# Fourier time features, attention and a top-two expert layer

A Trainium2 kernel in raw Bass, and a series of changes to it. Each change is traced through the code, then its result is given.

The vector and scalar engines first turn the ids into harmonic features, which are written to `feat_dram` and fetched back one batch pair at a time. Each compute engine then runs a `body` of 64 slots per pair: PE computes scores into four PSUM banks, the scalar engine takes exponentials, the vector engine takes maxima and low-order parts, and gpsimd scales weights and normalises. The same slots carry `prep` for the next pair through `r_bank`, and `ffn` and `ffn_out` for the previous pair through `f_bank` and `r_bank`. Buffers such as `h`, `kh`, `v` and `m` have two halves chosen by pair parity. Counting semaphores order the engines.

## The kernel

This version passes the check below.

~~~python
import math
from contextlib import ExitStack
import numpy as np
import concourse.bass as bass
from concourse import mybir
B, S, C = 16, 512, 64
HEADS, KD = 8, 64
NE = 6
EP = NE // 2
HARM, PERIODS = 3, (7.0, 24.0, 12.0, 1.0)
FD = 2 * HARM * len(PERIODS)
FR = FD + 1
PAIRS = B // 2
TOK = 2 * S
HP = 2 * HEADS
HH = HP // 2
SLOTS = 4 * HP
PV_AT, MT_AT, TURN_AT = 13, 19, 22
GROUPS = 4
GCOL = B * S // GROUPS
LN_EPS = 1e-5
SCORE_SCALE = float(np.float32(1.0) / np.sqrt(KD // HEADS).astype(np.float32))
LAYOUT, WIDTH = {}, 0
for _name, _w in (("wv", 128), ("rw1", 128), ("e1", EP * 128), ("fourier", 7), ("wq", HEADS * 128),
                  ("wk", 128), ("wo", 4 * C), ("w1", 128), ("wres", 128), ("w2", C), ("gamma", C),
                  ("beta", C), ("rw2", NE), ("rb1", 1), ("e1b", EP), ("e2", EP * 128), ("e2b", EP),
                  ("e3", EP * 128), ("e3b", NE * C), ("ident", 128), ("rank", NE)):
    LAYOUT[_name] = (WIDTH, WIDTH + _w)
    WIDTH += _w
SPLIT = LAYOUT["e1"][1]
EARLY = LAYOUT["wq"][0]
P_H1, P_TOK, P_LNA, P_LNA2, P_LNB, P_LNB2 = (0, 2), (4, 6), 7, 10, 18, 21
P_T, P_V = (25, 27), (29, 31)
F_FIN, F_LN, F_LN2, F_T, F_R, F_L = 16, 17, 21, (25, 27), (29, 31), 33
F_GATE = 35
F_H1 = {(0, 0): 35, (0, 1): 36, (0, 2): 38, (1, 0): 43, (1, 1): 45, (1, 2): 46}
F_H2 = {(0, 0): 39, (0, 1): 41, (0, 2): 42, (1, 0): 48, (1, 1): 49, (1, 2): 51}
F_Y = (44, 46, 48, 50, 53, 55, 57, 59)
def tower(nc, ids, consts, out):
    F32, F32R, I32 = mybir.dt.float32, mybir.dt.float32r, mybir.dt.int32
    ALU, ACT, AX = mybir.AluOpType, mybir.ActivationFunctionType, mybir.AxisListType
    feat_dram = nc.dram_tensor("feat_scratch", (GROUPS, FR, GCOL), F32, kind="Internal").ap()
    ctx = ExitStack()
    with ctx:
        def sb(name, shape, dt=F32):
            return ctx.enter_context(nc.sbuf_tensor(name, shape, dt))
        def pb(name):
            return ctx.enter_context(nc.psum_tensor(name, [128, 512], F32))
        def sem(name):
            return ctx.enter_context(nc.semaphore(name))
        cst = sb("cst", [128, WIDTH])
        def k(name):
            return cst[:, LAYOUT[name][0]:LAYOUT[name][1]]
        wsp = sb("wsp", [128, SPLIT], F32R)
        qk = sb("qk", [128, HEADS, 128], F32R)
        per_turn = sb("per_turn", [128, 1])
        power = sb("power", [128, 8])
        feat = sb("feat", [128, TOK])
        h1t = sb("h1t", [128, TOK])
        tok = sb("tok", [128, 8, 128])
        xc = [sb(f"xc{n}", [128, 8, C]) for n in range(3)]
        sq = [sb(f"sq{n}", [128, 8, C]) for n in range(3)]
        st = [sb(f"st{n}", [128, 5, 8]) for n in range(3)]
        h = sb("h", [128, 2, 8, C])
        xn = sb("xn", [128, 8, 2, C])
        kh = sb("kh", [128, 2, 2, S], F32R)
        kl = sb("kl", [128, 2, 2, S], F32R)
        v = sb("v", [128, 2, 2, 4, C])
        g = sb("g", [128, 2, S], F32R)
        p = sb("p", [128, 16, S])
        nmax = sb("nmax", [128, 16])
        z = sb("z", [128, 2, 8])
        rz = sb("rz", [128, 2, 8])
        woz = sb("woz", [128, 2, 8, C])
        mt = sb("mt", [128, S])
        m = sb("m", [128, 2, 2, 4, HEADS, C])
        flat = m[:, :, :, :, :, :].rearrange("q a b j n c -> q (a b j n c)")
        ang, turns, ids_sb = (flat[:, n * GCOL:(n + 1) * GCOL] for n in range(3))
        ids_sb = ids_sb.bitcast(I32)
        hatt = sb("hatt", [128, 8, C])
        x2 = sb("x2", [128, 8, 2, C])
        xh = sb("xh", [128, TOK], F32R)
        xl = sb("xl", [128, TOK], F32R)
        rh = sb("rh", [128, TOK])
        gt = sb("gt", [128, 9, 8, NE])
        gs = sb("gs", [128, 10, 8])
        e1t = sb("e1t", [128, EP, S])
        e2t = sb("e2t", [128, EP, TOK])
        y = sb("y", [128, 2, NE, C])
        ys = sb("ys", [128, 2, 4, C])
        o = sb("o", [128, 8, C])
        s_bank = [pb(f"s_bank{n}") for n in range(4)]
        m_bank, g_bank, r_bank, f_bank = pb("m_bank"), pb("g_bank"), pb("r_bank"), pb("f_bank")
        (load_ids, load_cst, load_cst2, stored, feat_in, feat_zero) = [
            sem(x) for x in ("load_ids", "load_cst", "load_cst2", "stored", "feat_in", "feat_zero")]
        (inverse, power_set, angle, sine, feats, wsplit, qk_ps, qk_hi, qk_lo) = [
            sem(x) for x in ("inverse", "power_set", "angle", "sine", "feats", "wsplit", "qk_ps", "qk_hi", "qk_lo")]
        (score, maxed, expd, rzd, wozd, pvd, mtd, turned_ps, mevd, gps, ghi, glo) = [
            sem(x) for x in ("score", "maxed", "expd", "rzd", "wozd", "pvd", "mtd", "turned_ps", "mevd", "gps", "ghi", "glo")]
        (h1_ps, h1_sb, tok_ps, tok_sb, h_sb, t_ps, kh_sb, kl_sb, v_ps, v_sb) = [
            sem(x) for x in ("h1_ps", "h1_sb", "tok_ps", "tok_sb", "h_sb", "t_ps", "kh_sb", "kl_sb", "v_ps", "v_sb")]
        ln_dve = [sem(f"ln_dve{n}") for n in range(3)]
        ln_pool = [sem(f"ln_pool{n}") for n in range(3)]
        (fin_ps, hatt_sb, x2t_ps, xh_sb, xl_sb, rh_ps, rh_sb, l_ps, gate, gate_act) = [
            sem(x) for x in ("fin_ps", "hatt_sb", "x2t_ps", "xh_sb", "xl_sb", "rh_ps", "rh_sb", "l_ps", "gate", "gate_act")]
        (e1_ps, e1_sb, e2_ps, e2_sb, y_ps, y_sb, y_pool, gated) = [
            sem(x) for x in ("e1_ps", "e1_sb", "e2_ps", "e2_sb", "y_ps", "y_sb", "y_pool", "gated")]
        LN_DVE, LN_POOL = 4, (6, 5, 5)
        GATE = 22
        def wait(eng, s, value):
            if isinstance(value, int) and value <= 0:
                return
            eng.wait_ge(s, value)
        block = ctx.enter_context(nc.Block())
        @block.sync
        def _(sp):
            sp.dma_start(ids_sb[:, :], ids).then_inc(load_ids, 16)
            sp.dma_start(cst[:, 0:EARLY], consts[:, 0:EARLY]).then_inc(load_cst, 16)
            sp.dma_start(cst[:, EARLY:], consts[:, EARLY:]).then_inc(load_cst2, 16)
            sp.wait_ge(feats, 1)
            for q in range(GROUPS):
                sp.dma_start(feat_dram[q, :, :], ang[32 * q:32 * q + FR, :]).then_inc(stored, 16)
            sp.wait_ge(stored, 16 * GROUPS)
            sp.wait_ge(feat_zero, 1)
            def fetch(i, grp, half):
                wait(sp, tok_ps, 2 * i)
                sp.dma_start(feat[0:FR, :], feat_dram[grp, :, half * TOK:(half + 1) * TOK]).then_inc(feat_in, 16)
            def store(i):
                sp.wait_ge(y_pool, 40 * i + 40)
                for b2 in range(2):
                    dst = out[2 * i + b2, :, :].rearrange("(h d) c -> d h c", d=KD)
                    sp.dma_start(dst, o[64 * b2:64 * b2 + 64, :, :]).then_inc(stored, 16)
            fetch(0, 0, 0)
            fetch(1, 0, 1)
            fetch(2, 1, 0)
            with sp.Fori(1, PAIRS - 3, 2) as i:
                fetch(i + 2, (i + 1) // 2, 1)
                store(i - 1)
                fetch(i + 3, (i + 3) // 2, 0)
                store(i)
            fetch(PAIRS - 1, GROUPS - 1, 1)
            for n in range(PAIRS - 4, PAIRS):
                store(n)
            sp.wait_ge(stored, 16 * GROUPS + 32 * PAIRS)
        @block.tensor
        def _(pe):
            wsl = {"wv": wsp[:, LAYOUT["wv"][0]:LAYOUT["wv"][1]],
                   "rw1": wsp[:, LAYOUT["rw1"][0]:LAYOUT["rw1"][1]],
                   "e1": wsp[:, LAYOUT["e1"][0]:LAYOUT["e1"][1]]}
            def both(dst, weights, high, low):
                pe.matmul(dst, weights, high, start=True, stop=False)
                return pe.matmul(dst, weights, low, start=False, stop=True)
            def scores(i, par, c):
                n, mm = c // 4, c % 4
                if mm == 0:
                    pe.wait_ge(glo, HP * i + n + 1)
                wait(pe, expd, SLOTS * i + c - 3)
                both(s_bank[mm][:, :], g[:, n % 2, mm * 128:(mm + 1) * 128],
                     kh[:, par, n // HEADS, :], kl[:, par, n // HEADS, :]).then_inc(score, 1)
            def queries(i, par, n):
                wait(pe, glo, HP * i + n)
                if n % 2 == 1:
                    wait(pe, mevd, HH * i + (n - 5) // 2)
                if n == 0:
                    wait(pe, kl_sb, 4 * i + 4)
                both(g_bank[:, :], qk[:, n % HEADS, :], kh[:, par, n // HEADS, :],
                     kl[:, par, n // HEADS, :]).then_inc(gps, 1)
            def pv(i, a, mm):
                if mm == 0:
                    pe.wait_ge(wozd, 2 * (HH * i + a) + 2)
                    wait(pe, mtd, HH * i + a)
                for hh in range(2):
                    last = pe.matmul(m_bank[64 * hh:64 * hh + 64, :], woz[:, a % 2, 4 * hh + mm, :],
                                     p[:, 8 * (a % 2) + 4 * hh + mm, :], start=(mm == 0), stop=(mm == 3))
                last.then_inc(pvd, 1)
            def turn(i, a, latest):
                pe.wait_ge(mtd, HH * i + a + 1)
                pe.wait_ge(glo, latest)
                for jj in range(4):
                    last = pe.transpose(g_bank[:, jj * 128:(jj + 1) * 128], mt[:, jj * 128:(jj + 1) * 128], k("ident"))
                last.then_inc(turned_ps, 1)
            def prep(kk, par, slot):
                for c in range(2):
                    if slot == P_H1[c]:
                        if c == 0:
                            pe.wait_ge(feat_in, 16 * kk + 16)
                        else:
                            pe.wait_ge(h1_sb, 2 * kk + 1)
                        pe.matmul(r_bank[:, :], k("w1"), feat[:, c * S:(c + 1) * S], start=True,
                                  stop=True).then_inc(h1_ps, 1)
                    if slot == P_TOK[c]:
                        pe.wait_ge(h1_sb, 2 * kk + 2)
                        if c:
                            pe.wait_ge(tok_sb, 2 * kk + 1)
                        for t in range(4):
                            cols = slice((4 * c + t) * 128, (4 * c + t + 1) * 128)
                            pe.matmul(r_bank[:, t * 128:(t + 1) * 128], feat[:, cols], k("wres"), start=True,
                                      stop=False, skip_group_check=True)
                            last = pe.matmul(r_bank[:, t * 128:t * 128 + C], h1t[:, cols], k("w2"), start=False,
                                             stop=True, skip_group_check=True)
                        last.then_inc(tok_ps, 1)
                    if slot == P_T[c]:
                        if c == 0:
                            pe.wait_ge(ln_pool[1], 5 * kk + 5)
                        else:
                            pe.wait_ge(kl_sb, 4 * kk + 2)
                        for t in range(4):
                            src = xn[:, 4 * c + t, :, :].rearrange("q a c -> q (a c)")
                            last = pe.transpose(r_bank[:, t * 128:(t + 1) * 128], src, k("ident"))
                        last.then_inc(t_ps, 1)
                    if slot == P_V[c]:
                        if c == 0:
                            pe.wait_ge(kl_sb, 4 * kk + 4)
                        else:
                            pe.wait_ge(v_sb, 4 * kk + 2)
                        def by_value_row(x):
                            return x[:, par, c, :].rearrange("q (a b) -> q b a", a=8)
                        both(r_bank[:, :], wsl["wv"], by_value_row(kh), by_value_row(kl)).then_inc(v_ps, 1)
            def ffn(i, par, slot):
                if slot == F_FIN:
                    pe.wait_ge(mevd, HH * i + HH)
                    for jj in range(4):
                        for b2 in range(2):
                            last = pe.matmul(f_bank[64 * b2:64 * b2 + 64, :], v[:, par, b2, jj, :],
                                             m[:, par, b2, jj, :, :], start=(jj == 0), stop=(jj == 3))
                    last.then_inc(fin_ps, 1)
                for c in range(2):
                    if slot == F_T[c]:
                        if c == 0:
                            pe.wait_ge(ln_pool[2], 5 * i + 5)
                        else:
                            pe.wait_ge(xl_sb, 2 * i + 1)
                        for t in range(4):
                            src = x2[:, 4 * c + t, :, :].rearrange("q a c -> q (a c)")
                            last = pe.transpose(f_bank[:, t * 128:(t + 1) * 128], src, k("ident"))
                        last.then_inc(x2t_ps, 1)
                    if slot == F_R[c]:
                        pe.wait_ge(xl_sb, 2 * i + 2)
                        if c:
                            pe.wait_ge(rh_sb, 2 * i + 1)
                        both(f_bank[:, :], wsl["rw1"], xh[:, c * S:(c + 1) * S],
                             xl[:, c * S:(c + 1) * S]).then_inc(rh_ps, 1)
                if slot == F_L:
                    pe.wait_ge(rh_sb, 2 * i + 2)
                    for t in range(8):
                        last = pe.matmul(f_bank[:, t * NE:(t + 1) * NE], rh[:, t * 128:(t + 1) * 128], k("rw2"),
                                         start=True, stop=True)
                    last.then_inc(l_ps, 1)
                for c in range(2):
                    for e in range(EP):
                        if slot == F_H1[c, e]:
                            if c == 0 and e == 0:
                                pe.wait_ge(gate, GATE * i + 2)
                            elif e:
                                pe.wait_ge(e1_sb, 6 * i + 3 * c + e)
                            else:
                                pe.wait_ge(e2_sb, 6 * i + 3)
                            both(f_bank[:, :], wsl["e1"][:, e * 128:(e + 1) * 128], xh[:, c * S:(c + 1) * S],
                                 xl[:, c * S:(c + 1) * S]).then_inc(e1_ps, 1)
                        if slot == F_H2[c, e]:
                            if e == 0:
                                pe.wait_ge(e1_sb, 6 * i + 3 * c + 3)
                            else:
                                pe.wait_ge(e2_sb, 6 * i + 3 * c + e)
                            pe.matmul(f_bank[:, :], k("e2")[:, e * 128:(e + 1) * 128], e1t[:, e, :], start=True,
                                      stop=True).then_inc(e2_ps, 1)
            def ffn_out(i, slot, prepped):
                for t in range(8):
                    if slot == F_Y[t]:
                        if t == 0:
                            if prepped:
                                pe.wait_ge(v_sb, 4 * (i + 2) + 4)
                            else:
                                wait(pe, y_sb, 8 * i)
                        else:
                            pe.wait_ge(y_sb, 8 * i + t)
                        if t % 4 == 0:
                            pe.wait_ge(e2_sb, 6 * i + 3 * (t // 4) + 3)
                        for e in range(EP):
                            last = pe.matmul(r_bank[:, e * 128:(e + 1) * 128], e2t[:, e, t * 128:(t + 1) * 128],
                                             k("e3")[:, e * 128:(e + 1) * 128], start=True, stop=True)
                        last.then_inc(y_ps, 1)
            def body(i, par, prev, nxt):
                for slot in range(SLOTS):
                    scores(i, par, slot)
                    if slot % 4 == 0 and (slot + 4 < SLOTS or nxt):
                        if slot + 4 < SLOTS:
                            queries(i, par, slot // 4 + 1)
                        else:
                            queries(i + 1, 1 - par, 0)
                    if slot % 2 == PV_AT % 2:
                        if slot >= PV_AT:
                            pv(i, (slot - PV_AT) // 8, (SLOTS + slot - PV_AT) % 8 // 2)
                        elif prev:
                            pv(i - 1, (SLOTS + slot - PV_AT) // 8, (SLOTS + slot - PV_AT) % 8 // 2)
                    if slot % 8 == TURN_AT % 8:
                        latest = HP * i + min(slot // 4 + 2, HP + nxt)
                        if slot >= TURN_AT:
                            turn(i, (slot - TURN_AT) // 8, latest)
                        elif prev:
                            turn(i - 1, (SLOTS + slot - TURN_AT) // 8, latest)
                    if nxt:
                        prep(i + 1, 1 - par, slot)
                    if prev:
                        ffn(i - 1, 1 - par, slot)
                        ffn_out(i - 1, slot, nxt)
            pe.wait_ge(load_cst, 16)
            pe.wait_ge(load_cst2, 16)
            for n in range(HEADS):
                pe.matmul(s_bank[n // 4][:, (n % 4) * 128:(n % 4 + 1) * 128], k("wq")[:, n * 128:(n + 1) * 128],
                          k("wk"), start=True, stop=True).then_inc(qk_ps, 1)
            pe.wait_ge(wsplit, 2)
            for slot in range(P_V[1] + 1):
                prep(0, 0, slot)
            pe.wait_ge(qk_lo, 2)
            queries(0, 0, 0)
            body(0, 0, False, True)
            with pe.Fori(1, PAIRS - 1, 2) as i:
                body(i, 1, True, True)
                body(i + 1, 0, True, True)
            body(PAIRS - 1, 1, True, False)
            for slot in range(SLOTS):
                if slot < PV_AT and slot % 2 == PV_AT % 2:
                    pv(PAIRS - 1, (SLOTS + slot - PV_AT) // 8, (SLOTS + slot - PV_AT) % 8 // 2)
                if slot < TURN_AT and slot % 8 == TURN_AT % 8:
                    turn(PAIRS - 1, (SLOTS + slot - TURN_AT) // 8, HP * PAIRS)
                ffn(PAIRS - 1, 1, slot)
                ffn_out(PAIRS - 1, slot, False)
        @block.scalar
        def _(act):
            def exps(i, c):
                act.wait_ge(maxed, SLOTS * i + c + 1)
                wait(act, pvd, 4 * (HH * i + c // 8 - 2) + c % 4 + 1)
                nc.scalar.activation(p[:, c % 16, :], s_bank[c % 4][:, :], ACT.Exp, bias=nmax[:, c % 16:c % 16 + 1],
                                     accum_out=z[:, c // 8 % 2, c % 8:c % 8 + 1]).then_inc(expd, 1)
            def queries_high(i, n):
                act.wait_ge(gps, HP * i + n + 1)
                nc.scalar.copy(g[:, n % 2, :], g_bank[:, :]).then_inc(ghi, 1)
            def copy_mt(i, a):
                act.wait_ge(pvd, 4 * (HH * i + a) + 4)
                nc.scalar.copy(mt[:, :], m_bank[:, :]).then_inc(mtd, 1)
            def copy_m(i, par, a):
                act.wait_ge(turned_ps, HH * i + a + 1)
                nc.scalar.copy(m[:, par, a // 4, :, 2 * (a % 4):2 * (a % 4) + 2, :].rearrange("q j n c -> q j (n c)"),
                               g_bank[:, :].rearrange("q (j c) -> q j c", j=4)).then_inc(mevd, 1)
            def head_pairs(i, par, slot, inner, prev):
                if slot % 8 == MT_AT % 8:
                    if slot >= MT_AT:
                        if inner:
                            copy_mt(i, (slot - MT_AT) // 8)
                    elif prev:
                        copy_mt(i - 1, (SLOTS + slot - MT_AT) // 8)
                if slot % 8 == TURN_AT % 8:
                    if slot >= TURN_AT:
                        if inner:
                            copy_m(i, par, (slot - TURN_AT) // 8)
                    elif prev:
                        copy_m(i - 1, 1 - par, (SLOTS + slot - TURN_AT) // 8)
            def prep(kk, par, slot):
                for c in range(2):
                    if slot == P_H1[c]:
                        act.wait_ge(h1_ps, 2 * kk + c + 1)
                        nc.scalar.activation(h1t[:, c * S:(c + 1) * S], r_bank[:, :], ACT.Relu).then_inc(h1_sb, 1)
                    if slot == P_T[c]:
                        act.wait_ge(t_ps, 2 * kk + c + 1)
                        for b2 in range(2):
                            nc.scalar.copy(keys(kh, par, b2, c), turned(b2)).then_inc(kh_sb, 1)
                    if slot == P_V[c]:
                        act.wait_ge(v_ps, 2 * kk + c + 1)
                        src = r_bank[:, :].rearrange("q (a b d) -> q a b d", b=2, d=C)
                        nc.scalar.copy(v[0:64, par, c, :, :], src[0:64, :, 0, :]).then_inc(v_sb, 1)
                        nc.scalar.copy(v[64:128, par, c, :, :], src[64:128, :, 1, :]).then_inc(v_sb, 1)
            def ffn(i, slot):
                for c in range(2):
                    if slot == F_T[c]:
                        act.wait_ge(x2t_ps, 2 * i + c + 1)
                        nc.scalar.copy(xh[:, c * S:(c + 1) * S], f_bank[:, :]).then_inc(xh_sb, 1)
                    if slot == F_R[c]:
                        act.wait_ge(rh_ps, 2 * i + c + 1)
                        nc.scalar.activation(rh[:, c * S:(c + 1) * S], f_bank[:, :], ACT.Relu,
                                             bias=k("rb1")).then_inc(rh_sb, 1)
                    for e in range(EP):
                        if slot == F_H1[c, e]:
                            act.wait_ge(e1_ps, 6 * i + 3 * c + e + 1)
                            nc.scalar.activation(e1t[:, e, :], f_bank[:, :], ACT.Relu,
                                                 bias=k("e1b")[:, e:e + 1]).then_inc(e1_sb, 1)
                if slot == F_GATE:
                    act.wait_ge(gate, GATE * i + 2)
                    nc.scalar.activation(gt[:, 1, :, :], gt[:, 0, :, :], ACT.Exp).then_inc(gate_act, 1)
                if slot == F_GATE + 5:
                    act.wait_ge(gate, GATE * i + 16)
                    nc.scalar.activation(gs[:, 7, :], gs[:, 6, :], ACT.Exp).then_inc(gate_act, 1)
            def body(i, par, prev, nxt):
                for slot in range(SLOTS):
                    exps(i, slot)
                    if slot % 4 == 0:
                        if slot + 4 < SLOTS:
                            queries_high(i, slot // 4 + 1)
                        elif nxt:
                            queries_high(i + 1, 0)
                    head_pairs(i, par, slot, True, prev)
                    if nxt:
                        prep(i + 1, 1 - par, slot)
                    if prev:
                        ffn(i - 1, slot)
            def keys(t, par, b2, c):
                return t[:, par, b2, :].rearrange("q (d hh) -> q d hh", d=8)[:, :, 32 * c:32 * c + 32].rearrange(
                    "q d (h e) -> q d h e", h=4)
            def turned(b2):
                return r_bank[:, :].rearrange("q (h b e d) -> q b d h e", h=4, b=2, e=8)[:, b2, :, :, :]
            act.wait_ge(angle, 9)
            nc.scalar.activation(turns[:, :], ang[:, :], ACT.Sin).then_inc(sine, 1)
            for q in range(2):
                act.wait_ge(qk_ps, 4 * q + 4)
                nc.scalar.activation(qk[:, 4 * q:4 * q + 4, :], s_bank[q][:, :].rearrange("q (n c) -> q n c", n=4),
                                     ACT.Copy, scale=SCORE_SCALE).then_inc(qk_hi, 1)
            for slot in range(P_V[1] + 2):
                prep(0, 0, slot)
            queries_high(0, 0)
            body(0, 0, False, True)
            with act.Fori(1, PAIRS - 1, 2) as i:
                body(i, 1, True, True)
                body(i + 1, 0, True, True)
            body(PAIRS - 1, 1, True, False)
            for slot in range(SLOTS):
                head_pairs(PAIRS, 0, slot, False, True)
                ffn(PAIRS - 1, slot)
        @block.vector
        def _(dve):
            def maxima(i, c):
                dve.wait_ge(score, SLOTS * i + c + 1)
                nc.vector.tensor_reduce(nmax[:, c % 16:c % 16 + 1], s_bank[c % 4][:, :], AX.X, ALU.max,
                                        negate=True).then_inc(maxed, 1)
            def queries_low(i, n):
                dve.wait_ge(ghi, HP * i + n + 1)
                nc.vector.tensor_tensor(g[64:128, n % 2, :], g_bank[64:128, :], g[64:128, n % 2, :].bitcast(F32),
                                        ALU.subtract).then_inc(glo, 1)
            def recip_sums(i, a):
                dve.wait_ge(expd, SLOTS * i + 8 * a + 8)
                nc.vector.reciprocal(rz[:, a % 2, :], z[:, a % 2, :]).then_inc(rzd, 1)
            def mean(n, i, x):
                nc.vector.tensor_reduce(st[n][:, 0, :], x, AX.X, ALU.add).then_inc(ln_dve[n], 1)
                dve.wait_ge(ln_dve[n], LN_DVE * i + 1)
                nc.vector.tensor_scalar(st[n][:, 1, :], st[n][:, 0, :], -1.0 / C, None,
                                        ALU.mult).then_inc(ln_dve[n], 1)
            def rstd(n, i):
                dve.wait_ge(ln_pool[n], LN_POOL[n] * i + 2)
                nc.vector.tensor_reduce(st[n][:, 2, :], sq[n][:, :, :], AX.X, ALU.add).then_inc(ln_dve[n], 1)
                dve.wait_ge(ln_dve[n], LN_DVE * i + 3)
                nc.vector.tensor_scalar(st[n][:, 3, :], st[n][:, 2, :], 1.0 / C, LN_EPS, ALU.mult,
                                        ALU.add).then_inc(ln_dve[n], 1)
            def keys(t, par, b2, c):
                return t[:, par, b2, :].rearrange("q (d hh) -> q d hh", d=8)[:, :, 32 * c:32 * c + 32].rearrange(
                    "q d (h e) -> q d h e", h=4)
            def turned(b2):
                return r_bank[:, :].rearrange("q (h b e d) -> q b d h e", h=4, b=2, e=8)[:, b2, :, :, :]
            def prep(kk, par, slot):
                for c in range(2):
                    if slot == P_TOK[c]:
                        dve.wait_ge(tok_ps, 2 * kk + c + 1)
                        nc.vector.tensor_copy(tok[:, 4 * c:4 * c + 4, :],
                                              r_bank[:, :].rearrange("q (t c) -> q t c", t=4)).then_inc(tok_sb, 1)
                    if slot == P_T[c]:
                        for b2 in range(2):
                            dve.wait_ge(kh_sb, 4 * kk + 2 * c + 2)
                            nc.vector.tensor_tensor(keys(kl, par, b2, c), turned(b2),
                                                    keys(kh, par, b2, c).bitcast(F32),
                                                    ALU.subtract).then_inc(kl_sb, 1)
                if slot == P_LNA:
                    dve.wait_ge(tok_sb, 2 * kk + 2)
                    mean(0, kk, tok[:, :, 0:C])
                if slot == P_LNA2:
                    rstd(0, kk)
                if slot == P_LNB:
                    dve.wait_ge(ln_pool[0], 6 * kk + 6)
                    nc.vector.scalar_tensor_tensor(out=h[:, par, :, :], in0=tok[:, :, C:], scalar=0.1,
                                                   in1=xc[0][:, :, :], op0=ALU.mult, op1=ALU.add).then_inc(h_sb, 1)
                    dve.wait_ge(h_sb, kk + 1)
                    mean(1, kk, h[:, par, :, :])
                if slot == P_LNB2:
                    rstd(1, kk)
            def bcast(x):
                return x.unsqueeze(2).to_broadcast([128, 8, NE])
            def gating(i, part):
                base = GATE * i
                def done(n, ins):
                    ins.then_inc(gate, 1)
                def after(n):
                    dve.wait_ge(gate, base + n)
                rank = k("rank").unsqueeze(1).to_broadcast([128, 8, NE])
                logits = f_bank[:, 0:8 * NE].rearrange("q (t e) -> q t e", t=8)
                G, V = (lambda n: gt[:, n, :, :]), (lambda n: gs[:, n, :])
                tt, red = nc.vector.tensor_tensor, nc.vector.tensor_reduce
                if part == 0:
                    dve.wait_ge(l_ps, i + 1)
                    done(1, red(V(0), logits, AX.X, ALU.max))
                    after(1)
                    done(2, tt(G(0), logits, bcast(V(0)), ALU.subtract))
                if part == 1:
                    dve.wait_ge(gate_act, 2 * i + 1)
                    done(3, red(V(1), G(1), AX.X, ALU.add))
                    after(3)
                    done(4, nc.vector.reciprocal(V(2), V(1)))
                    after(4)
                    done(5, tt(G(2), G(1), bcast(V(2)), ALU.mult))
                if part == 2:
                    after(5)
                    done(6, red(V(3), G(2), AX.X, ALU.max))
                    after(6)
                    done(7, tt(G(3), G(2), bcast(V(3)), ALU.is_equal))
                    after(7)
                    done(8, tt(G(3), G(3), rank, ALU.mult))
                if part == 3:
                    after(8)
                    done(9, red(V(4), G(3), AX.X, ALU.max))
                    after(9)
                    done(10, tt(G(4), G(3), bcast(V(4)), ALU.is_equal))
                    after(10)
                    done(11, nc.vector.scalar_tensor_tensor(out=G(5), in0=G(4), scalar=-2.0, in1=G(2), op0=ALU.mult,
                                                            op1=ALU.add))
                if part == 4:
                    after(11)
                    done(12, red(V(5), G(5), AX.X, ALU.max))
                    after(12)
                    done(13, tt(G(6), G(5), bcast(V(5)), ALU.is_equal))
                    after(13)
                    done(14, tt(G(6), G(6), rank, ALU.mult))
                    after(14)
                    done(15, red(V(8), G(6), AX.X, ALU.max))
                    done(16, tt(V(6), V(5), V(3), ALU.subtract))
                if part == 5:
                    after(15)
                    done(17, tt(G(7), G(6), bcast(V(8)), ALU.is_equal))
                    dve.wait_ge(gate_act, 2 * i + 2)
                    done(18, nc.vector.tensor_scalar(V(9), V(7), 1.0, None, ALU.add))
                    after(18)
                    done(19, nc.vector.reciprocal(V(0), V(9)))
                    after(19)
                    done(20, tt(V(1), V(7), V(0), ALU.mult))
                if part == 6:
                    after(20)
                    tt(G(0), G(4), bcast(V(0)), ALU.mult).then_inc(gate, 1)
                    tt(G(1), G(7), bcast(V(1)), ALU.mult).then_inc(gate, 1)
                    after(22)
                    tt(G(8), G(0), G(1), ALU.add).then_inc(gated, 1)
            def ffn(i, par, slot):
                if slot == F_LN:
                    dve.wait_ge(fin_ps, i + 1)
                    nc.vector.tensor_tensor(hatt[:, :, :], h[:, par, :, :],
                                            f_bank[:, :].rearrange("q (t c) -> q t c", t=8),
                                            ALU.add).then_inc(hatt_sb, 1)
                    dve.wait_ge(hatt_sb, i + 1)
                    mean(2, i, hatt[:, :, :])
                if slot == F_LN2:
                    rstd(2, i)
                for c in range(2):
                    if slot == F_T[c]:
                        dve.wait_ge(xh_sb, 2 * i + c + 1)
                        nc.vector.tensor_tensor(xl[:, c * S:(c + 1) * S], f_bank[:, :],
                                                xh[:, c * S:(c + 1) * S].bitcast(F32),
                                                ALU.subtract).then_inc(xl_sb, 1)
                    for e in range(EP):
                        if slot == F_H2[c, e]:
                            dve.wait_ge(e2_ps, 6 * i + 3 * c + e + 1)
                            nc.vector.tensor_scalar(e2t[:, e, c * S:(c + 1) * S], f_bank[:, :],
                                                    k("e2b")[:, e:e + 1], 0.0, ALU.add, ALU.max).then_inc(e2_sb, 1)
                if slot == F_L + 1:
                    gating(i, 0)
                for part in range(1, 7):
                    if slot == F_GATE + part + (part > 4):
                        gating(i, part)
                for t in range(8):
                    if slot == F_Y[t]:
                        dve.wait_ge(y_ps, 8 * i + t + 1)
                        if t >= 2:
                            dve.wait_ge(y_pool, 40 * i + 5 * t - 5)
                        nc.vector.tensor_tensor(y[:, t % 2, :, :].rearrange("q e c -> q (e c)"), r_bank[:, 0:NE * C],
                                                k("e3b"), ALU.add).then_inc(y_sb, 1)
            def body(i, par, prev, nxt):
                for slot in range(SLOTS):
                    maxima(i, slot)
                    if slot % 4 == 1:
                        if slot + 4 < SLOTS:
                            queries_low(i, slot // 4 + 1)
                        elif nxt:
                            queries_low(i + 1, 0)
                    if slot % 8 == 1:
                        if slot >= 8:
                            recip_sums(i, slot // 8 - 1)
                        elif prev:
                            recip_sums(i - 1, HH - 1)
                    if nxt:
                        prep(i + 1, 1 - par, slot)
                    if prev:
                        ffn(i - 1, 1 - par, slot)
            def four(n):
                return cst[:, LAYOUT["fourier"][0] + n:LAYOUT["fourier"][0] + n + 1]
            period, harm, phase, quarter, shift, amp, one = (four(n) for n in range(7))
            two_pi = float(np.float32(2.0 * math.pi))
            c1 = 6.28125
            c2 = float(np.float32(int((2 * math.pi - c1) * 2 ** 21)) / 2 ** 21)
            c3 = float(np.float32(2 * math.pi - c1 - c2))
            magic = 1.5 * 2 ** 23
            pi = 3.1415925
            dve.wait_ge(load_ids, 16)
            dve.wait_ge(load_cst, 16)
            A, T = ang[:, :], turns[:, :]
            ts, stt = nc.vector.tensor_scalar, nc.vector.scalar_tensor_tensor
            nc.vector.memset(feat[:, :], 0.0).then_inc(feat_zero, 1)
            nc.vector.reciprocal(per_turn[:, :], period).then_inc(inverse, 1)
            dve.wait_ge(inverse, 1)
            ts(A, ids_sb[:, :], two_pi, per_turn[:, 0:1], ALU.mult, ALU.mult).then_inc(angle, 1)
            dve.wait_ge(angle, 1)
            ts(A, A, harm, phase, ALU.mult, ALU.add).then_inc(angle, 1)
            dve.wait_ge(angle, 2)
            ts(T, A, 1.0 / (2.0 * math.pi), quarter, ALU.mult, ALU.add).then_inc(angle, 1)
            dve.wait_ge(angle, 3)
            ts(T, T, magic, magic, ALU.add, ALU.subtract).then_inc(angle, 1)
            for n, cn in enumerate((c1, c2, c3)):
                dve.wait_ge(angle, 4 + n)
                stt(out=A, in0=T, scalar=-cn, in1=A, op0=ALU.mult, op1=ALU.add).then_inc(angle, 1)
            dve.wait_ge(angle, 7)
            ts(A, A, shift, pi, ALU.add, ALU.min).then_inc(angle, 1)
            dve.wait_ge(angle, 8)
            ts(A, A, -pi, None, ALU.max).then_inc(angle, 1)
            nc.vector.tensor_copy(wsp[:, :], cst[:, 0:SPLIT]).then_inc(wsplit, 1)
            dve.wait_ge(wsplit, 1)
            nc.vector.tensor_tensor(wsp[64:128, :], cst[64:128, 0:SPLIT], wsp[64:128, :].bitcast(F32),
                                    ALU.subtract).then_inc(wsplit, 1)
            dve.wait_ge(sine, 1)
            ts(A, T, amp, one, ALU.mult, ALU.add).then_inc(feats, 1)
            for q in range(2):
                dve.wait_ge(qk_hi, q + 1)
                stt(out=qk[64:128, 4 * q:4 * q + 4, :].rearrange("q n c -> q (n c)"), in0=s_bank[q][64:128, :],
                    scalar=SCORE_SCALE, in1=qk[64:128, 4 * q:4 * q + 4, :].rearrange("q n c -> q (n c)").bitcast(F32),
                    op0=ALU.mult, op1=ALU.subtract).then_inc(qk_lo, 1)
            for slot in range(P_V[1] + 2):
                prep(0, 0, slot)
            queries_low(0, 0)
            body(0, 0, False, True)
            with dve.Fori(1, PAIRS - 1, 2) as i:
                body(i, 1, True, True)
                body(i + 1, 0, True, True)
            body(PAIRS - 1, 1, True, False)
            for slot in range(SLOTS):
                if slot == 1:
                    recip_sums(PAIRS - 1, HH - 1)
                ffn(PAIRS - 1, 1, slot)
        @block.gpsimd
        def _(pool):
            def over_sums(i, a):
                pool.wait_ge(rzd, HH * i + a + 1)
                for hh in range(2):
                    nc.gpsimd.tensor_tensor(woz[:, a % 2, 4 * hh:4 * hh + 4, :],
                                            k("wo").rearrange("q (m c) -> q m c", m=4),
                                            rz[:, a % 2, 4 * hh:4 * hh + 4].unsqueeze(2).to_broadcast([128, 4, C]),
                                            ALU.mult).then_inc(wozd, 1)
            def wide(x):
                return x.unsqueeze(2).to_broadcast([128, 8, C])
            def centre(n, i, x):
                pool.wait_ge(ln_dve[n], LN_DVE * i + 2)
                nc.gpsimd.tensor_tensor(xc[n][:, :, :], x, wide(st[n][:, 1, :]), ALU.add).then_inc(ln_pool[n], 1)
                pool.wait_ge(ln_pool[n], LN_POOL[n] * i + 1)
                nc.gpsimd.tensor_tensor(sq[n][:, :, :], xc[n][:, :, :], xc[n][:, :, :],
                                        ALU.mult).then_inc(ln_pool[n], 1)
            def normalise(n, i, *dsts):
                pool.wait_ge(ln_dve[n], LN_DVE * i + 4)
                nc.gpsimd.tensor_tensor(st[n][:, 4, :], st[n][:, 3, :], power[:, :], ALU.pow).then_inc(ln_pool[n], 1)
                pool.wait_ge(ln_pool[n], LN_POOL[n] * i + 3)
                for dst in dsts:
                    nc.gpsimd.tensor_tensor(dst, xc[n][:, :, :], wide(st[n][:, 4, :]),
                                            ALU.mult).then_inc(ln_pool[n], 1)
            def prep(kk, par, slot):
                if slot == P_LNA:
                    centre(0, kk, tok[:, :, 0:C])
                if slot == P_LNA2:
                    normalise(0, kk, xc[0][:, :, :])
                    pool.wait_ge(ln_pool[0], 6 * kk + 4)
                    for n, (w, op) in enumerate((("gamma", ALU.mult), ("beta", ALU.add))):
                        nc.gpsimd.tensor_tensor(xc[0][:, :, :], xc[0][:, :, :],
                                                k(w).unsqueeze(1).to_broadcast([128, 8, C]), op).then_inc(ln_pool[0], 1)
                        if n == 0:
                            pool.wait_ge(ln_pool[0], 6 * kk + 5)
                if slot == P_LNB:
                    centre(1, kk, h[:, par, :, :])
                if slot == P_LNB2:
                    normalise(1, kk, xn[:, :, 0, :], xn[:, :, 1, :])
            def ffn(i, slot):
                if slot == F_LN:
                    centre(2, i, hatt[:, :, :])
                if slot == F_LN2:
                    normalise(2, i, x2[:, :, 0, :], x2[:, :, 1, :])
                for t in range(8):
                    if slot == F_Y[t]:
                        base = 40 * i + 5 * t
                        if t == 0:
                            pool.wait_ge(gated, i + 1)
                            pool.wait_ge(stored, 16 * GROUPS + 32 * i)
                        pool.wait_ge(y_sb, 8 * i + t + 1)
                        yt, s2 = y[:, t % 2, :, :], ys[:, t % 2, :, :]
                        tt = nc.gpsimd.tensor_tensor
                        tt(yt, yt, gt[:, 8, t, :].unsqueeze(2).to_broadcast([128, NE, C]),
                           ALU.mult).then_inc(y_pool, 1)
                        pool.wait_ge(y_pool, base + 1)
                        tt(s2[:, 0:3, :], yt[:, 0:3, :], yt[:, 3:6, :], ALU.add).then_inc(y_pool, 1)
                        pool.wait_ge(y_pool, base + 2)
                        tt(s2[:, 3, :], s2[:, 0, :], s2[:, 1, :], ALU.add).then_inc(y_pool, 1)
                        tt(s2[:, 2, :], s2[:, 2, :], hatt[:, t, :], ALU.add).then_inc(y_pool, 1)
                        pool.wait_ge(y_pool, base + 4)
                        tt(o[:, t, :], s2[:, 2, :], s2[:, 3, :], ALU.add).then_inc(y_pool, 1)
            def body(i, par, prev, nxt):
                for slot in range(SLOTS):
                    if slot % 8 == 1:
                        if slot >= 8:
                            over_sums(i, slot // 8 - 1)
                        elif prev:
                            over_sums(i - 1, HH - 1)
                    if nxt:
                        prep(i + 1, 1 - par, slot)
                    if prev:
                        ffn(i - 1, slot)
            nc.gpsimd.memset(power[:, :], -0.5).then_inc(power_set, 1)
            pool.wait_ge(power_set, 1)
            pool.wait_ge(load_cst2, 16)
            for slot in range(P_V[1] + 2):
                prep(0, 0, slot)
            body(0, 0, False, True)
            with pool.Fori(1, PAIRS - 1, 2) as i:
                body(i, 1, True, True)
                body(i + 1, 0, True, True)
            body(PAIRS - 1, 1, True, False)
            for slot in range(SLOTS):
                if slot == 1:
                    over_sums(PAIRS - 1, HH - 1)
                ffn(PAIRS - 1, slot)
def laid_out(x):
    w = {n[3:]: np.asarray(a) for n, a in x.items() if n.startswith("L0_")}
    def rows(a):
        a = np.asarray(a, np.float32)
        a = a.reshape(a.shape[0], -1)
        return np.concatenate([a, np.zeros((128 - a.shape[0], a.shape[1]), np.float32)], 0)
    def every_row(a):
        return np.repeat(a.reshape(1, -1), 128, 0)
    def diagonal(a):
        d = np.zeros((EP, 2, a.shape[1], 2, a.shape[2]), np.float32)
        for e in range(2):
            d[:, e, :, e, :] = a[e::2]
        return d.transpose(1, 2, 0, 3, 4).reshape(2 * a.shape[1], -1)
    def cols(a):
        return a.reshape(EP, 2 * C).T
    parts = {}
    parts["wv"] = np.tile(w["attn_Wv"].T, (2, 2))
    r1 = np.tile(w["ffn_router_w1"], (2, 1))
    parts["rw1"] = np.concatenate([r1, np.zeros((128, 128 - r1.shape[1]), np.float32)], 1)
    parts["e1"] = np.tile(w["ffn_expert_w1"].transpose(1, 0, 2).reshape(C, -1), (2, 1))
    wq = w["attn_Wq"].reshape(HEADS, KD, C).transpose(1, 0, 2)
    parts["wq"] = rows(np.concatenate([wq, wq], 2))
    parts["wk"] = rows(np.tile(w["attn_Wk"], (1, 2)))
    wo = w["attn_Wo"].T.reshape(C, 8, C).transpose(1, 0, 2).reshape(4, 128, C)
    parts["wo"] = wo.transpose(1, 0, 2).reshape(128, -1)
    parts["w1"] = rows(np.concatenate([w["tok_W1"], w["tok_b1"].reshape(1, -1)], 0))
    zero = np.zeros((FD, C), np.float32)
    parts["wres"] = rows(np.concatenate([
        np.concatenate([zero, w["tok_b2"].reshape(1, -1)], 0),
        np.concatenate([w["tok_Wres"], w["tok_bres"].reshape(1, -1)], 0)], 1))
    parts["w2"] = w["tok_W2"]
    parts["gamma"], parts["beta"] = every_row(w["tok_gamma"]), every_row(w["tok_beta"])
    one = np.ones(1, np.float32)
    parts["rw2"] = rows(np.concatenate([w["ffn_router_w2"], w["ffn_router_b2"].reshape(1, -1)], 0))
    parts["rb1"] = rows(np.concatenate([w["ffn_router_b1"], one]).reshape(-1, 1))
    parts["e1b"], parts["e2b"] = cols(w["ffn_expert_b1"]), cols(w["ffn_expert_b2"])
    parts["e2"], parts["e3"] = diagonal(w["ffn_expert_w2"]), diagonal(w["ffn_expert_w3"])
    parts["e3b"] = every_row(w["ffn_expert_b3"])
    parts["ident"] = np.eye(128, dtype=np.float32)
    parts["rank"] = every_row(np.arange(NE, 0, -1, dtype=np.float32))
    n = len(PERIODS)
    f = np.zeros((32, 7), np.float32)
    f[:, 0] = 1.0
    f[:FD, 0] = np.repeat(np.array(PERIODS, np.float32), 2 * HARM)
    f[:FD, 1] = np.tile(np.repeat(np.arange(1, HARM + 1, dtype=np.float32), 2), n)
    f[:FD, 2] = np.repeat(w["tok_ph"].reshape(-1), 2)
    f[:FD, 3] = np.tile(np.array([0.0, 0.25], np.float32), n * HARM)
    f[:FD, 4] = np.tile(np.array([0.0, math.pi / 2], np.float32), n * HARM)
    f[:FD, 5] = np.repeat(w["tok_hw"].reshape(-1), 2)
    f[FD, 6] = 1.0
    parts["fourier"] = np.tile(f, (GROUPS, 1))
    consts = np.zeros((128, WIDTH), np.float32)
    for name, (a, b) in LAYOUT.items():
        consts[:, a:b] = parts[name]
    t = np.stack([np.asarray(x[name]) for name in ("x", "itok_BS_0_23", "itok_BS_0_11", "itok_BS_0_30")])
    t = t.reshape(n, GROUPS, 2, 2, HEADS, KD).transpose(1, 0, 2, 4, 3, 5).reshape(GROUPS, n, GCOL)
    ids = np.zeros((GROUPS, 32, GCOL), t.dtype)
    ids[:, :FD] = np.repeat(t, 2 * HARM, 1)
    return ids.reshape(128, GCOL), consts
def kernel(**inputs):
    import concourse.bacc as bacc
    from concourse.bass_utils import run_bass_kernel_spmd
    ids, consts = laid_out(inputs)
    nc = bacc.Bacc("TRN2", target_bir_lowering=False, num_devices=1)
    ids_d = nc.dram_tensor("ids", ids.shape, mybir.dt.from_np(ids.dtype), kind="ExternalInput").ap()
    cst_d = nc.dram_tensor("consts", consts.shape, mybir.dt.float32, kind="ExternalInput").ap()
    out_d = nc.dram_tensor("tower_out", (B, S, C), mybir.dt.float32, kind="ExternalOutput").ap()
    tower(nc, ids_d, cst_d, out_d)
    r = run_bass_kernel_spmd(nc, [{"ids": ids, "consts": consts}], core_ids=[0])
    return r.results[0]["tower_out"]
~~~

## The check

Each version is built for the chip and then run in the instruction-level simulator with its race detector on. The run must end, and the outputs must be finite and agree with the reference within bounds. A version can fail by a data race (a PSUM bank conflict among them), a semaphore race, a deadlock, NaN or inf, wrong values, a read of memory that it has not written, or a refusal by the build. The simulator fills memory that was never written with NaN and refuses most reads of bytes that still belong to an earlier tile.

## Change 1, to the kernel above

~~~diff
--- before.py
+++ after.py
@@ -560,7 +560,7 @@
                                                 xh[:, c * S:(c + 1) * S].bitcast(F32),
                                                 ALU.subtract).then_inc(xl_sb, 1)
                     for e in range(EP):
-                        if slot == F_H2[c, e]:
+                        if slot == F_H2[c, e] + 1:
                             dve.wait_ge(e2_ps, 6 * i + 3 * c + e + 1)
                             nc.vector.tensor_scalar(e2t[:, e, c * S:(c + 1) * S], f_bank[:, :],
                                                     k("e2b")[:, e:e + 1], 0.0, ALU.add, ALU.max).then_inc(e2_sb, 1)
@@ -570,7 +570,7 @@
                     if slot == F_GATE + part + (part > 4):
                         gating(i, part)
                 for t in range(8):
-                    if slot == F_Y[t]:
+                    if slot == F_Y[t] + 1:
                         dve.wait_ge(y_ps, 8 * i + t + 1)
                         if t >= 2:
                             dve.wait_ge(y_pool, 40 * i + 5 * t - 5)
@@ -691,7 +691,7 @@
                 if slot == F_LN2:
                     normalise(2, i, x2[:, :, 0, :], x2[:, :, 1, :])
                 for t in range(8):
-                    if slot == F_Y[t]:
+                    if slot == F_Y[t] + 1:
                         base = 40 * i + 5 * t
                         if t == 0:
                             pool.wait_ge(gated, i + 1)
~~~

The vector engine's reads of f_bank into e2t and of r_bank into y, and gpsimd's work on y, each move one slot later, while the tensor engine's slots stay. Two things are to be checked: whether PE's write to r_bank at P_H1[0] in the next body is ordered after the y read at slot 60, and whether each e2_sb wait in ffn is met without a cycle.

`F_Y[7]` is 59, so the vector engine reads `r_bank` into `y` at slot 60, behind `maxima(i, 60)`. The next `r_bank` write is the `h1_ps` matmul in slot 0 of the next body, j. There `scores` comes before `prep`. Its `expd` wait, 64j - 3, reaches only the exp of chunk 60 and does not cover the read. Its `glo` wait is 16j + 1, and that increment is `queries_low(j, 0)` in vector slot 61. The Trainium skill's PSUM page says VectorE's queue is strict FIFO, so the read is over by then.

The `e2t` reads now stand at slots 40, 42, 43, 49, 50 and 52. PE awaits `e2_sb` counts 6i + 1 to 6i + 5 at slots 41, 42, 43, 49 and 51, and 6i + 6 at 53. Slots 42, 43 and 49 share a number with the read that meets them. In each, PE has already issued that slot's score, and the needed `e2_ps` matmul came a slot earlier. At 49 `queries_low(i, 13)` needs nothing of PE later than its query at slot 48. No read needs later PE work, so no circle forms.

Verdict: it passes the check.

Result: the version passed the check.

## Change 2, on top of change 1

~~~diff
--- before.py
+++ after.py
@@ -15,7 +15,7 @@
 HP = 2 * HEADS
 HH = HP // 2
 SLOTS = 4 * HP
-PV_AT, MT_AT, TURN_AT = 13, 19, 22
+PV_AT, MT_AT, TURN_AT = 12, 18, 22
 GROUPS = 4
 GCOL = B * S // GROUPS
 LN_EPS = 1e-5
@@ -29,8 +29,8 @@
     WIDTH += _w
 SPLIT = LAYOUT["e1"][1]
 EARLY = LAYOUT["wq"][0]
-P_H1, P_TOK, P_LNA, P_LNA2, P_LNB, P_LNB2 = (0, 2), (4, 6), 7, 10, 18, 21
-P_T, P_V = (25, 27), (29, 31)
+P_H1, P_TOK, P_LNA, P_LNA2, P_LNB, P_LNB2 = (0, 2), (4, 6), 7, 10, 14, 17
+P_T, P_V = (21, 23), (25, 27)
 F_FIN, F_LN, F_LN2, F_T, F_R, F_L = 16, 17, 21, (25, 27), (29, 31), 33
 F_GATE = 35
 F_H1 = {(0, 0): 35, (0, 1): 36, (0, 2): 38, (1, 0): 43, (1, 1): 45, (1, 2): 46}
@@ -53,6 +53,9 @@
             return cst[:, LAYOUT[name][0]:LAYOUT[name][1]]
         wsp = sb("wsp", [128, SPLIT], F32R)
         qk = sb("qk", [128, HEADS, 128], F32R)
+        ids_sb = sb("ids_sb", [128, GCOL], I32)
+        ang = sb("ang", [128, GCOL])
+        turns = sb("turns", [128, GCOL])
         per_turn = sb("per_turn", [128, 1])
         power = sb("power", [128, 8])
         feat = sb("feat", [128, TOK])
@@ -74,9 +77,6 @@
         woz = sb("woz", [128, 2, 8, C])
         mt = sb("mt", [128, S])
         m = sb("m", [128, 2, 2, 4, HEADS, C])
-        flat = m[:, :, :, :, :, :].rearrange("q a b j n c -> q (a b j n c)")
-        ang, turns, ids_sb = (flat[:, n * GCOL:(n + 1) * GCOL] for n in range(3))
-        ids_sb = ids_sb.bitcast(I32)
         hatt = sb("hatt", [128, 8, C])
         x2 = sb("x2", [128, 8, 2, C])
         xh = sb("xh", [128, TOK], F32R)
@@ -132,15 +132,14 @@
                     sp.dma_start(dst, o[64 * b2:64 * b2 + 64, :, :]).then_inc(stored, 16)
             fetch(0, 0, 0)
             fetch(1, 0, 1)
-            fetch(2, 1, 0)
-            with sp.Fori(1, PAIRS - 3, 2) as i:
-                fetch(i + 2, (i + 1) // 2, 1)
+            with sp.Fori(1, PAIRS - 1, 2) as i:
+                sp_grp = (i + 1) // 2
+                fetch(i + 1, sp_grp, 0)
                 store(i - 1)
-                fetch(i + 3, (i + 3) // 2, 0)
+                fetch(i + 2, sp_grp, 1)
                 store(i)
-            fetch(PAIRS - 1, GROUPS - 1, 1)
-            for n in range(PAIRS - 4, PAIRS):
-                store(n)
+            store(PAIRS - 2)
+            store(PAIRS - 1)
             sp.wait_ge(stored, 16 * GROUPS + 32 * PAIRS)
         @block.tensor
         def _(pe):
@@ -159,8 +158,8 @@
                      kh[:, par, n // HEADS, :], kl[:, par, n // HEADS, :]).then_inc(score, 1)
             def queries(i, par, n):
                 wait(pe, glo, HP * i + n)
-                if n % 2 == 1:
-                    wait(pe, mevd, HH * i + (n - 5) // 2)
+                if n % 2 == 0:
+                    wait(pe, mevd, HH * i + n // 2 - 2)
                 if n == 0:
                     wait(pe, kl_sb, 4 * i + 4)
                 both(g_bank[:, :], qk[:, n % HEADS, :], kh[:, par, n // HEADS, :],
@@ -288,11 +287,11 @@
                             queries(i, par, slot // 4 + 1)
                         else:
                             queries(i + 1, 1 - par, 0)
-                    if slot % 2 == PV_AT % 2:
+                    if slot % 2 == 0:
                         if slot >= PV_AT:
-                            pv(i, (slot - PV_AT) // 8, (SLOTS + slot - PV_AT) % 8 // 2)
+                            pv(i, (slot - PV_AT) // 8, (slot - PV_AT) % 8 // 2)
                         elif prev:
-                            pv(i - 1, (SLOTS + slot - PV_AT) // 8, (SLOTS + slot - PV_AT) % 8 // 2)
+                            pv(i - 1, (SLOTS + slot - PV_AT) // 8, (slot - PV_AT) % 8 // 2)
                     if slot % 8 == TURN_AT % 8:
                         latest = HP * i + min(slot // 4 + 2, HP + nxt)
                         if slot >= TURN_AT:
@@ -320,8 +319,8 @@
                 body(i + 1, 0, True, True)
             body(PAIRS - 1, 1, True, False)
             for slot in range(SLOTS):
-                if slot < PV_AT and slot % 2 == PV_AT % 2:
-                    pv(PAIRS - 1, (SLOTS + slot - PV_AT) // 8, (SLOTS + slot - PV_AT) % 8 // 2)
+                if slot < PV_AT and slot % 2 == 0:
+                    pv(PAIRS - 1, (SLOTS + slot - PV_AT) // 8, (slot - PV_AT) % 8 // 2)
                 if slot < TURN_AT and slot % 8 == TURN_AT % 8:
                     turn(PAIRS - 1, (SLOTS + slot - TURN_AT) // 8, HP * PAIRS)
                 ffn(PAIRS - 1, 1, slot)
@@ -456,11 +455,11 @@
                 return r_bank[:, :].rearrange("q (h b e d) -> q b d h e", h=4, b=2, e=8)[:, b2, :, :, :]
             def prep(kk, par, slot):
                 for c in range(2):
-                    if slot == P_TOK[c]:
+                    if slot == P_TOK[c] + 1:
                         dve.wait_ge(tok_ps, 2 * kk + c + 1)
                         nc.vector.tensor_copy(tok[:, 4 * c:4 * c + 4, :],
                                               r_bank[:, :].rearrange("q (t c) -> q t c", t=4)).then_inc(tok_sb, 1)
-                    if slot == P_T[c]:
+                    if slot == P_T[c] + 1:
                         for b2 in range(2):
                             dve.wait_ge(kh_sb, 4 * kk + 2 * c + 2)
                             nc.vector.tensor_tensor(keys(kl, par, b2, c), turned(b2),
@@ -554,7 +553,7 @@
                 if slot == F_LN2:
                     rstd(2, i)
                 for c in range(2):
-                    if slot == F_T[c]:
+                    if slot == F_T[c] + 1:
                         dve.wait_ge(xh_sb, 2 * i + c + 1)
                         nc.vector.tensor_tensor(xl[:, c * S:(c + 1) * S], f_bank[:, :],
                                                 xh[:, c * S:(c + 1) * S].bitcast(F32),
~~~

PV_AT, MT_AT and the prep slots move earlier, some vector reads move later, ids_sb, ang and turns get their own buffers, the sync loop is regrouped, and queries waits on mevd at even n. Two things are to be checked: whether all SBUF buffers together fit in a partition, and whether each mevd value awaited in queries comes from a turn that PE issues earlier.

`WIDTH` adds up to 3,802 floats, so `cst` takes 15,208 bytes per partition. `p` and `m` take 32,768 each, and `GCOL` is 2,048, so the three new buffers take 8,192 each, 24,576 together. In the version it starts from these were slices of `m` and cost nothing. Everything from `cst` through `e1t` comes to 202,796 bytes. The Trainium skill's SBUF page gives 224 KiB per partition less 16 KiB of DMA scratch, about 208 KiB. That leaves about 10,000, and `e2t`, 3 x 1024 floats, asks for 12,288.

`queries(0, 0, 6)` is issued at slot 20 and now awaits `mevd` at 6 // 2 - 2 = 1. That increment is `copy_m` for head pair 0, which needs `turned_ps` from the `turn` at PE slot 22, behind the wait. This is a deadlock. A third fault is `P_LNB` at 14: `prep` overwrites the half of `h` that `ffn` reads at 17. Both need a running program, while allocation happens during the build, so the build stops at `e2t`.

Verdict: the build refuses it.

Result: the version was refused by the build.

~~~text
AssertionError: ran out of SBUF while allocating tensor e2t (dt.float32[128, 3, 1024]); need 12288B, have 9984B (base=219360, top=229344)
  line 802, in kernel: tower(nc, ids_d, cst_d, out_d)
  line 88, in tower: e2t = sb("e2t", [128, EP, TOK])
  line 46, in sb: return ctx.enter_context(nc.sbuf_tensor(name, shape, dt))
~~~

## Change 3, to the kernel above

~~~diff
--- before.py
+++ after.py
@@ -288,11 +288,11 @@
                             queries(i, par, slot // 4 + 1)
                         else:
                             queries(i + 1, 1 - par, 0)
-                    if slot % 2 == PV_AT % 2:
+                    if slot % 2 == 0:
                         if slot >= PV_AT:
-                            pv(i, (slot - PV_AT) // 8, (SLOTS + slot - PV_AT) % 8 // 2)
+                            pv(i, (slot - PV_AT) // 8, (slot - PV_AT) % 8 // 2)
                         elif prev:
-                            pv(i - 1, (SLOTS + slot - PV_AT) // 8, (SLOTS + slot - PV_AT) % 8 // 2)
+                            pv(i - 1, (SLOTS + slot - PV_AT) // 8, (slot - PV_AT) % 8 // 2)
                     if slot % 8 == TURN_AT % 8:
                         latest = HP * i + min(slot // 4 + 2, HP + nxt)
                         if slot >= TURN_AT:
@@ -320,8 +320,8 @@
                 body(i + 1, 0, True, True)
             body(PAIRS - 1, 1, True, False)
             for slot in range(SLOTS):
-                if slot < PV_AT and slot % 2 == PV_AT % 2:
-                    pv(PAIRS - 1, (SLOTS + slot - PV_AT) // 8, (SLOTS + slot - PV_AT) % 8 // 2)
+                if slot < PV_AT and slot % 2 == 0:
+                    pv(PAIRS - 1, (SLOTS + slot - PV_AT) // 8, (slot - PV_AT) % 8 // 2)
                 if slot < TURN_AT and slot % 8 == TURN_AT % 8:
                     turn(PAIRS - 1, (SLOTS + slot - TURN_AT) // 8, HP * PAIRS)
                 ffn(PAIRS - 1, 1, slot)
~~~

The tensor engine now issues pv on even slots, with PV_AT still 13, and the chunk index drops its SLOTS term. Two things are to be checked: whether pv still visits each head pair's four chunks once and in order, across the body boundary and in the tail, and whether the scalar engine's pvd waits in copy_mt and exps at slot 19 can be met by pv at slot 20.

With `PV_AT` 13, even slots from 14 give `(slot - PV_AT) % 8` of 1, 3, 5, 7, and halving gives chunks 0 to 3. Head pair a thus has its chunks at 14 + 8a, 16 + 8a, 18 + 8a and 20 + 8a. Slot 62 issues pair 6, chunk 0. In the next body slots 0, 2 and 4 give 51, 53 and 55 // 8 = 6, with -13, -11 and -9 modulo 8 equal to 3, 5 and 7: chunks 1, 2, 3. Slots 6 to 12 give pair 7, chunks 0 to 3. The tail uses the same slots. `SLOTS` is a multiple of 8, so dropping it changes no index.

`exps(i, 19)` awaits `pvd` 32i + 4, and `copy_mt(i, 0)` after it awaits the same count, which chunk 3 supplies at PE slot 20. Before that matmul PE needs `expd` 64i + 17, the exp of chunk 16, and `glo` 16i + 6. That `glo` comes from vector slot 17, fed by scalar slot 16. Chunk 16's exp needs no `pv` after that of slot 14. PE therefore reaches slot 20's `pv` without scalar slot 19, and both waits are met.

Verdict: it passes the check.

Result: the version passed the check.

## Change 4, on top of change 3

~~~diff
--- before.py
+++ after.py
@@ -15,7 +15,7 @@
 HP = 2 * HEADS
 HH = HP // 2
 SLOTS = 4 * HP
-PV_AT, MT_AT, TURN_AT = 13, 19, 22
+PV_AT, MT_AT, TURN_AT = 12, 18, 22
 GROUPS = 4
 GCOL = B * S // GROUPS
 LN_EPS = 1e-5
@@ -29,8 +29,8 @@
     WIDTH += _w
 SPLIT = LAYOUT["e1"][1]
 EARLY = LAYOUT["wq"][0]
-P_H1, P_TOK, P_LNA, P_LNA2, P_LNB, P_LNB2 = (0, 2), (4, 6), 7, 10, 18, 21
-P_T, P_V = (25, 27), (29, 31)
+P_H1, P_TOK, P_LNA, P_LNA2, P_LNB, P_LNB2 = (0, 2), (4, 6), 7, 10, 14, 17
+P_T, P_V = (21, 23), (25, 27)
 F_FIN, F_LN, F_LN2, F_T, F_R, F_L = 16, 17, 21, (25, 27), (29, 31), 33
 F_GATE = 35
 F_H1 = {(0, 0): 35, (0, 1): 36, (0, 2): 38, (1, 0): 43, (1, 1): 45, (1, 2): 46}
@@ -456,11 +456,11 @@
                 return r_bank[:, :].rearrange("q (h b e d) -> q b d h e", h=4, b=2, e=8)[:, b2, :, :, :]
             def prep(kk, par, slot):
                 for c in range(2):
-                    if slot == P_TOK[c]:
+                    if slot == P_TOK[c] + 1:
                         dve.wait_ge(tok_ps, 2 * kk + c + 1)
                         nc.vector.tensor_copy(tok[:, 4 * c:4 * c + 4, :],
                                               r_bank[:, :].rearrange("q (t c) -> q t c", t=4)).then_inc(tok_sb, 1)
-                    if slot == P_T[c]:
+                    if slot == P_T[c] + 1:
                         for b2 in range(2):
                             dve.wait_ge(kh_sb, 4 * kk + 2 * c + 2)
                             nc.vector.tensor_tensor(keys(kl, par, b2, c), turned(b2),
@@ -554,13 +554,13 @@
                 if slot == F_LN2:
                     rstd(2, i)
                 for c in range(2):
-                    if slot == F_T[c]:
+                    if slot == F_T[c] + 1:
                         dve.wait_ge(xh_sb, 2 * i + c + 1)
                         nc.vector.tensor_tensor(xl[:, c * S:(c + 1) * S], f_bank[:, :],
                                                 xh[:, c * S:(c + 1) * S].bitcast(F32),
                                                 ALU.subtract).then_inc(xl_sb, 1)
                     for e in range(EP):
-                        if slot == F_H2[c, e]:
+                        if slot == F_H2[c, e] + 1:
                             dve.wait_ge(e2_ps, 6 * i + 3 * c + e + 1)
                             nc.vector.tensor_scalar(e2t[:, e, c * S:(c + 1) * S], f_bank[:, :],
                                                     k("e2b")[:, e:e + 1], 0.0, ALU.add, ALU.max).then_inc(e2_sb, 1)
@@ -570,7 +570,7 @@
                     if slot == F_GATE + part + (part > 4):
                         gating(i, part)
                 for t in range(8):
-                    if slot == F_Y[t]:
+                    if slot == F_Y[t] + 1:
                         dve.wait_ge(y_ps, 8 * i + t + 1)
                         if t >= 2:
                             dve.wait_ge(y_pool, 40 * i + 5 * t - 5)
@@ -691,7 +691,7 @@
                 if slot == F_LN2:
                     normalise(2, i, x2[:, :, 0, :], x2[:, :, 1, :])
                 for t in range(8):
-                    if slot == F_Y[t]:
+                    if slot == F_Y[t] + 1:
                         base = 40 * i + 5 * t
                         if t == 0:
                             pool.wait_ge(gated, i + 1)
~~~

PV_AT, MT_AT and the prep slots from P_LNB on move earlier, and several vector and gpsimd steps run one slot after the tensor engine's. Two things are to be checked: whether PE's r_bank write at P_H1[0] follows the y read at slot 60, and whether ffn reads a half of h at F_LN before prep writes that half for a later pair at P_LNB.

The last `y` read of `r_bank` is at vector slot 60, and `queries_low(j, 0)` for the next body j follows at slot 61 of the same FIFO queue. In slot 0 of body j, `scores` awaits `glo` 16j + 1, that very increment, before `prep` writes `r_bank`. This place holds.

In the vector `body`, `prep(i + 1, 1 - par, slot)` and `ffn(i - 1, 1 - par, slot)` receive the same parity, so pairs i - 1 and i + 1 share one half of `h`. `P_LNB` is now 14: there `scalar_tensor_tensor` writes `h[:, par, :, :]` for pair i + 1. `F_LN` is still 17: there `hatt` is formed from `h[:, par, :, :]` plus the attention sum in `f_bank` for pair i - 1. In the version it starts from, the write stood at 18, after the read.

Both instructions are on the vector engine, which awaits `h_sb` between them, so there is no race. Bodies 1 to 6 run `prep` and `ffn` together, so pairs 0 to 5 add another pair's `h`. `hatt` then feeds the normalisation, the router, the experts and the final sum, and the output for those pairs is finite but wrong.

Verdict: it gives wrong values.

Result: the version gave wrong values.

~~~text
output 0 (16, 512, 64): relative error 5.229e-01 (under 2e-2 is asked for); farthest at (6, 173, 30): -4.49772310256958 for 2.6745502948760986
~~~

## Change 5, to the kernel above

~~~diff
--- before.py
+++ after.py
@@ -393,7 +393,7 @@
             def body(i, par, prev, nxt):
                 for slot in range(SLOTS):
                     exps(i, slot)
-                    if slot % 4 == 0:
+                    if slot % 4 == 1:
                         if slot + 4 < SLOTS:
                             queries_high(i, slot // 4 + 1)
                         elif nxt:
@@ -438,6 +438,9 @@
             def recip_sums(i, a):
                 dve.wait_ge(expd, SLOTS * i + 8 * a + 8)
                 nc.vector.reciprocal(rz[:, a % 2, :], z[:, a % 2, :]).then_inc(rzd, 1)
+            def copy_mt(i, a):
+                dve.wait_ge(pvd, 4 * (HH * i + a) + 4)
+                nc.vector.tensor_copy(mt[:, :], m_bank[:, :]).then_inc(mtd, 1)
             def mean(n, i, x):
                 nc.vector.tensor_reduce(st[n][:, 0, :], x, AX.X, ALU.add).then_inc(ln_dve[n], 1)
                 dve.wait_ge(ln_dve[n], LN_DVE * i + 1)
@@ -579,7 +582,7 @@
             def body(i, par, prev, nxt):
                 for slot in range(SLOTS):
                     maxima(i, slot)
-                    if slot % 4 == 1:
+                    if slot % 4 == 2:
                         if slot + 4 < SLOTS:
                             queries_low(i, slot // 4 + 1)
                         elif nxt:
~~~

In the bodies, queries_high and queries_low each run one slot later, and the vector block gains a copy_mt function that nothing calls. Two things are to be checked: whether the glo count named by latest in turn is reached by a queries_low that does not itself need PE to pass that turn, and whether queries_high overwrites a half of g only after scores has read it.

At PE slot 22 `turn` takes `latest` as 16i + 22 // 4 + 2 = 16i + 7. That increment is `queries_low(i, 6)`, now in vector slot 22. It needs `maxima(i, 22)`, whose score PE issues at the top of slot 22 before the turn. It also needs `ghi` from `queries_high(i, 6)` in scalar slot 21, fed by PE's query at slot 20. None of these is behind the turn. Slots 6, 14 and 62 pair with `queries_low` in the same slots, and 62 without a next body asks only for 16i + 16, from vector slot 58.

`queries_high(i, n)` writes `g[:, n % 2, :]` in scalar slot 4n - 3 after awaiting `gps` 16i + n + 1. The half's earlier readers on PE are the scores of n - 2, the last at PE slot 4n - 5, while the query that raises `gps` is at slot 4n - 4. The Trainium skill's TensorE page says matmuls complete in program order, so those reads are over.

The vector `copy_mt` is never called. `head_pairs` calls the scalar one, so `mtd` still rises once per head pair.

Verdict: it passes the check.

Result: the version passed the check.

## Change 6, on top of change 3

~~~diff
--- before.py
+++ after.py
@@ -15,7 +15,7 @@
 HP = 2 * HEADS
 HH = HP // 2
 SLOTS = 4 * HP
-PV_AT, MT_AT, TURN_AT = 13, 19, 22
+PV_AT, MT_AT, TURN_AT = 12, 18, 22
 GROUPS = 4
 GCOL = B * S // GROUPS
 LN_EPS = 1e-5
@@ -456,11 +456,11 @@
                 return r_bank[:, :].rearrange("q (h b e d) -> q b d h e", h=4, b=2, e=8)[:, b2, :, :, :]
             def prep(kk, par, slot):
                 for c in range(2):
-                    if slot == P_TOK[c]:
+                    if slot == P_TOK[c] + 1:
                         dve.wait_ge(tok_ps, 2 * kk + c + 1)
                         nc.vector.tensor_copy(tok[:, 4 * c:4 * c + 4, :],
                                               r_bank[:, :].rearrange("q (t c) -> q t c", t=4)).then_inc(tok_sb, 1)
-                    if slot == P_T[c]:
+                    if slot == P_T[c] + 1:
                         for b2 in range(2):
                             dve.wait_ge(kh_sb, 4 * kk + 2 * c + 2)
                             nc.vector.tensor_tensor(keys(kl, par, b2, c), turned(b2),
@@ -554,13 +554,13 @@
                 if slot == F_LN2:
                     rstd(2, i)
                 for c in range(2):
-                    if slot == F_T[c]:
+                    if slot == F_T[c] + 1:
                         dve.wait_ge(xh_sb, 2 * i + c + 1)
                         nc.vector.tensor_tensor(xl[:, c * S:(c + 1) * S], f_bank[:, :],
                                                 xh[:, c * S:(c + 1) * S].bitcast(F32),
                                                 ALU.subtract).then_inc(xl_sb, 1)
                     for e in range(EP):
-                        if slot == F_H2[c, e]:
+                        if slot == F_H2[c, e] + 1:
                             dve.wait_ge(e2_ps, 6 * i + 3 * c + e + 1)
                             nc.vector.tensor_scalar(e2t[:, e, c * S:(c + 1) * S], f_bank[:, :],
                                                     k("e2b")[:, e:e + 1], 0.0, ALU.add, ALU.max).then_inc(e2_sb, 1)
@@ -570,7 +570,7 @@
                     if slot == F_GATE + part + (part > 4):
                         gating(i, part)
                 for t in range(8):
-                    if slot == F_Y[t]:
+                    if slot == F_Y[t] + 1:
                         dve.wait_ge(y_ps, 8 * i + t + 1)
                         if t >= 2:
                             dve.wait_ge(y_pool, 40 * i + 5 * t - 5)
@@ -691,7 +691,7 @@
                 if slot == F_LN2:
                     normalise(2, i, x2[:, :, 0, :], x2[:, :, 1, :])
                 for t in range(8):
-                    if slot == F_Y[t]:
+                    if slot == F_Y[t] + 1:
                         base = 40 * i + 5 * t
                         if t == 0:
                             pool.wait_ge(gated, i + 1)
~~~

PV_AT and MT_AT each move one slot earlier, and the vector reads of tok, kl, xl, e2t and y, with gpsimd's work on y, move one slot later. Two things are to be checked: whether the second tok copy precedes the tok_sb wait at P_LNA in slot 7, and whether PE's r_bank write at P_H1[0] is ordered after the y read at slot 60.

In the vector `prep`, the loop over `c` comes first, and `P_TOK[1] + 1` is 7, so the second `tok` copy is issued there. Only after the loop does `if slot == P_LNA:` in the same slot await `tok_sb` 2kk + 2. The copy needs `tok_ps` from PE slot 6, which itself awaits `tok_sb` 2kk + 1 from vector slot 5. Each count comes from an earlier instruction, so slot 7 passes.

`F_Y[7] + 1` is 60, and the vector queue is a strict FIFO with `queries_low(j, 0)` at slot 61. In slot 0 of body j PE's `scores` awaits `glo` 16j + 1, that increment, before `prep` writes `r_bank`. The read is over by then.

The other moved reads keep their order. Each `e2t` read needs a matmul from one PE slot earlier, and PE issues a slot's score before it awaits `e2_sb`. `kl` and `xl` are written at slots 26 and 28, ahead of PE's waits on them at 27 and 29. `PV_AT` 12 puts chunk 3 of head pair a at PE slot 18 + 8a, where PE needs no exp past 17 + 8a, so the scalar `copy_mt` of that slot gets its `pvd` count. `P_LNB` at 18 still writes `h` after `F_LN` at 17 has read it.

Verdict: it passes the check.

Result: the version passed the check.
